# A change to a kernel

A Trainium2 kernel in raw Bass. Each change is traced through the code before it is run; then its result is given, and at the end why.

## The inputs

From the reference program:

~~~python
kernel_name = 'mk_flamingo_gated_d2_seqx_r8_ea9c28'
~~~

The reference program's inputs, by name, type and shape:

~~~text
x: float32 [4, 256, 256]
ctx_1024: float32 [4, 256, 128]
g_xattn: float32 [2]
g_ffn: float32 [2]
L0_xattn_in_proj_w: float32 [256, 128]
L0_xattn_conv_w: float32 [256, 4]
L0_xattn_conv_b: float32 [256]
L0_xattn_x_proj_w: float32 [40, 256]
L0_xattn_dt_proj_w: float32 [256, 8]
L0_xattn_dt_proj_b: float32 [256]
L0_xattn_A_log: float32 [256, 16]
L0_xattn_D: float32 [256]
L0_ffn_gate_w: float32 [14, 256]
L0_ffn_cls_w: float32 [14, 256]
L0_ffn_extra_scale: float32 [14]
L0_ffn_extra_bias: float32 [14]
L0_ffn_wg: float32 [14, 176, 256]
L0_ffn_wu: float32 [14, 176, 256]
L0_ffn_wd: float32 [14, 256, 176]
L0_ffn_sg: float32 [352, 256]
L0_ffn_su: float32 [352, 256]
L0_ffn_sd: float32 [256, 352]
L1_xattn_in_proj_w: float32 [256, 128]
L1_xattn_conv_w: float32 [256, 1, 4]
L1_xattn_conv_b: float32 [256]
L1_xattn_x_proj_w: float32 [40, 256]
L1_xattn_dt_proj_w: float32 [256, 8]
L1_xattn_dt_proj_b: float32 [256]
L1_xattn_A_log: float32 [256, 16]
L1_xattn_D: float32 [256]
L1_ffn_router_w: float32 [16, 256]
L1_ffn_router_bias: float32 [16]
L1_ffn_Wu: float32 [16, 256, 128]
L1_ffn_Wg: float32 [16, 256, 128]
L1_ffn_Wd: float32 [16, 128, 256]
L1_ffn_Su: float32 [1, 256, 256]
L1_ffn_Sg: float32 [1, 256, 256]
L1_ffn_Sd: float32 [1, 256, 256]
~~~

## The kernel

This version passes the check below. Parts that the changes do not touch are left out, as marked.

~~~python
from contextlib import ExitStack
import concourse.bass as bass
from concourse import mybir
import numpy as np
F32 = mybir.dt.float32
BF16 = mybir.dt.bfloat16
F32R = mybir.dt.float32r
U32 = mybir.dt.uint32
ALU = mybir.AluOpType
ACT = mybir.ActivationFunctionType
AX_X = mybir.AxisListType.X
P = 128
NB = 4
UNITS = 2 * NB
L = 256
D = 256
DCTX = 128
NH = D // P
NS = 16
DR = 8
TAPS = 4
NQ = NS // 2
GRP = 32
EXPERTS = (14, 16)
INTER = (176, 128)
SHARED = (352, 256)
PIECE = 256
HIDDEN = tuple(EXPERTS[y] * INTER[y] + SHARED[y] for y in range(2))
NP = tuple(HIDDEN[y] // PIECE for y in range(2))
WIDE = NH * 2 * PIECE
BLOCKS = 4
BT = 2 * L
EPS = 1e-5
SMALL = 16 * 6
GU_BANKS = 3
CONSTS = 5
ROUTER_STEPS = 16
SP_STEPS = 4
AFTER_SOFTPLUS = 6
LAST = {"S": 13, "first": 2 * NP[0] + 1, "L0": 2 * NP[0] + 1, "L1": 2 * NP[1] + 1, "L1 last": 2 * NP[1] + 1,
        "M": 2 * NP[1] + 1}
def scans(now, ahead):
    return [(half, 0, NQ - len(now) + i) for i, half in enumerate(now)] + [
        (half, 1, i) for i, half in enumerate(ahead)]
SCAN = {"S": scans(range(NQ), []), "first": scans([0, 2, 4, 6, 8, 10, 12, 13], [17, 19, 20]),
        "L0": scans([0, 3, 6, 9, 12], [15, 18, 21]), "L1": scans([0, 2, 4, 6, 8], [12, 14, 16]),
        "L1 last": scans([0, 2, 4, 6, 8], []), "M": []}
AHEAD = 3
FETCH = {kind: [(max(half - 1, 0), ahead, q) for half, ahead, q in SCAN[kind]
                if ahead or q != AHEAD or kind in ("S", "first")] +
               [(LAST[kind], 1, AHEAD) for half, ahead, q in SCAN[kind] if (ahead, q) == (1, 0)] for kind in SCAN}
BREP = {kind: [(max(half - (kind not in ['S', 'L1', 'L1 last', 'first']), 0), ahead, q) for half, ahead, q in FETCH[kind]] for kind in SCAN}
B_BY_VECTOR = {"S": [(0, q) for q in range(NQ)], "first": [(0, 0), (0, 1), (0, 2), (0, 6), (0, 7)], "L0": [],
               "L1": [], "L1 last": [], "M": []}
WEIGH = {kind: [(half + (kind != "S"), ahead, q) for half, ahead, q in SCAN[kind]] for kind in SCAN}
LAG = {'S': 1, 'first': 3, 'L0': 2, 'L1': 3, 'L1 last': 3, 'M': 0}
SUM = {kind: [(half + LAG[kind], ahead, q) for half, ahead, q in SCAN[kind]] for kind in SCAN}
GATE = {kind: max([half for half, ahead, q in SUM[kind] if not ahead] + [0]) for kind in SCAN}
TO_TURN = {'S': 1, 'first': 2, 'L0': 1, 'L1': 2, 'L1 last': 2, 'M': 0}
TURN_Y = {kind: GATE[kind] + TO_TURN[kind] for kind in SCAN}
TURN_X = {kind: TURN_Y[kind] + 2 for kind in SCAN}
LOGITS = {kind: TURN_X[kind] + 1 for kind in SCAN}
ROUTE = {kind: LOGITS[kind] + (kind != "S") for kind in SCAN}
BEGIN = {kind: GATE[kind] - 1 if (SCAN[kind] and SCAN[kind][-1][1]) else None for kind in SCAN}
PARTS = {"S": TURN_X["S"], "first": 2 * NP[0] - 1, "L0": 2 * NP[0] - 1, "L1": 2 * NP[1] - 1,
         "L1 last": 2 * NP[1] - 1, "M": None}
PREP = {0: [("conv", 1, 1)], 1: [("conv", 2, 0)], 2: [("proj", 1, 0)], 3: [("conv", 2, 1), ("dt", 1, 0)],
        4: [("conv", 3, 0)], 5: [("proj", 2, 0)], 6: [("conv", 3, 1), ("dt", 2, 0)], 8: [("proj", 3, 0)],
        9: [("dt", 3, 0)]}
EXP_AT, LN_AT = (0, 10), (1, 2)
SOFTPLUS_OUT = {(1, 3 + 2 * (g - 1) + i): [(g, (2 * i, 2 * i + 1))] for g in (1, 2, 3) for i in (0, 1)}
SPLIT_0 = {4: [(0, 0)], 7: [(0, 1)], 11: [(0, 2)]}
SPLIT_1 = {0: [(0, 3)], 2: [(0, 4)], 4: [(0, 5)], 10: [(0, 6)], 11: [(0, 7)], 13: [(0, 8)],
           15: [(0, 9)], 17: [(0, 10)]}
PK, at = {}, 0
for _name, _n in (("conv_b", NH), ("dt_b", NH), ("D", NH), ("A_log", NH * NS), ("xp", NH * P),
                  ("w_in", D), ("w_dt", D)):
    PK[_name] = (at, at + _n)
    at += _n
PKCOLS = at
RW = (2 * EXPERTS[0], EXPERTS[1])
def pieces_before(m, y):
    return NP[0] * m if y == 0 else NP[1] * m + NB * (NP[0] - NP[1])
def segments(y, j):
    out, f = [], j * PIECE
    while f < (j + 1) * PIECE:
        e = min(f // INTER[y], EXPERTS[y])
        end = (j + 1) * PIECE if e == EXPERTS[y] else min((e + 1) * INTER[y], (j + 1) * PIECE)
        out.append((f - j * PIECE, end - j * PIECE, e))
        f = end
    return out
def wait(eng, sem, value):
    if not isinstance(value, int) or value > 0:
        eng.wait_ge(sem, value)
def build(nc, x_in, ctx_in, pack_in, convw_in, gates_in, wide_in, down_in, router_in, rows_in, const_in,
          sel_in, out):
    with ExitStack() as stack:
        def sb(name, shape, dt=F32, on=stack):
            return on.enter_context(nc.sbuf_tensor(name, shape, dt))
        def ps(name, shape):
            return stack.enter_context(nc.psum_tensor(name, shape, F32))
        def sem(name):
            return stack.enter_context(nc.semaphore(name))
        x = sb("x", [P, NB, NH, D])
        down_w = sb("down_w", [P, NP[0], 2 * D])
        ident = sb("ident", [P, P])
        iota = sb("iota", [P, NS])
        sel = sb("sel", [P, 2 * NS], BF16)
        router_w = [sb(f"router_w{y}", [P, NH, RW[y]]) for y in range(2)]
        rows = sb("rows", [P, 2 * EXPERTS[0] + EXPERTS[1]])
        gates = sb("gates", [P, 4])
        gate_f = sb("gate_f", [P, 4])
        a_neg = sb("a_neg", [P, UNITS, NH, NS])
        d_col = sb("d_col", [P, UNITS, NH])
        minus_half = sb("minus_half", [P, NH])
        ones = sb("ones", [P, 1])
        eps = sb("eps", [P, NH])
        pause = sb("pause", [P, 1])
        u = sb("u", [P, NH, UNITS, L])
        delta = sb("delta", [P, NH, UNITS, L])
        bstack = sb("bstack", [P, UNITS, L], BF16)
        du = sb("du", [P, NH, L])
        a_now = sb("a_now", [P, NH, NS])
        decay = sb("decay", [P, 2, NH * 2 * L])
        state = sb("state", [P, 2, NH * 2 * L])
        b_now = sb("b_now", [P, 2, 2, L])
        c_now = sb("c_now", [P, 2, 2, L])
        acc = sb("acc", [P, NH, L])
        stat = [sb(f"{n}_stat", [P, NH, 6]) for n in "zx"]
        mv = [sb(f"{n}_mv", [P, NH, 2]) for n in "zx"]
        rstd = [sb(f"{n}_rstd", [P, NH]) for n in "zx"]
        normed = sb("normed", [P, NH, D])
        z_silu = sb("z_silu", [P, NH, L])
        xn_next = sb("xn_next", [P, NH, L])
        xn_hi = sb("xn_hi", [P, NH, L], F32R)
        xn_lo = sb("xn_lo", [P, NH, L], F32R)
        cw = [sb(f"cw{y}", [P, NH, EXPERTS[y] + 1]) for y in range(2)]
        cw_next = sb("cw_next", [P, NH, max(EXPERTS)])
        lg = sb("lg", [P, NH, 32])
        r_a = sb("r_a", [P, NH, NS])
        r_b = sb("r_b", [P, NH, NS])
        r_e = sb("r_e", [P, NH, NS])
        r_one = sb("r_one", [P, NH])
        r_sum = sb("r_sum", [P, NH])
        top = sb("top", [P, NH, 8])
        top_i = sb("top_i", [P, NH, 8], U32)
        top_f = sb("top_f", [P, NH, 8])
        mask = sb("mask", [P, NH, NS])
        th = sb("th", [P, NH, PIECE])
        hid = sb("hid", [P, 2, NH, PIECE])
        hid_t = sb("hid_t", [P, 2, NH, P])
        with ExitStack() as early:
            sb("place0", [P, 2 * WIDE], on=early)
            convw = [sb(f"convw{y}", [P, TAPS, D], on=early) for y in range(2)]
            w_taps = [sb(f"w_taps{y}", [P, TAPS, D], on=early) for y in range(2)]
            v_th = sb("v_th", [P, NH, BT], on=early)
            v_half = sb("v_half", [P, NH, BT], on=early)
            ctx_t = sb("ctx_t", [P, NB, L + TAPS - 1], on=early)
            pack = [sb(f"pack{y}", [P, PKCOLS], on=early) for y in range(2)]
            half_b = sb("half_b", [P, 2, NH], on=early)
            xdbl = sb("xdbl", [P, BT], on=early)
            rest = sb("rest", [P, BT], on=early)
            mid = sb("mid", [P, BT], BF16, on=early)
            sb("to_place6", [P, 4 * WIDE - NB * (L + TAPS - 1) - 2 * PKCOLS - 2 * NH - 5 * BT // 2], on=early)
            sp_q = sb("sp_q", [P, NH * BT], on=early)
            sp_w = sb("sp_w", [P, BLOCKS, NH * BT], on=early)
            sp_ln = sb("sp_ln", [P, BLOCKS, NH * BT], on=early)
        with ExitStack() as same_place:
            wide_raw = sb("wide_raw", [P, NP[0], 2, WIDE], on=same_place)
        wide_hl = sb("wide_hl", [P, NP[0], 2, WIDE], F32R)
        ps_gu = ps("ps_gu", [P, GU_BANKS, 512])
        ps_t = ps("ps_t", [P, 512])
        ps_out = ps("ps_out", [P, 512])
        ps_b = ps("ps_b", [P, 512])
        ps_c = ps("ps_c", [P, 512])
        ps_x = ps("ps_x", [P, 512])
        small_in = sem("small_in")
        rest_in = sem("rest_in")
        convw_in_s = [sem(f"convw_in{y}") for y in range(2)]
        x_loaded = sem("x_loaded")
        pack_in_s = [sem(f"pack_in{y}") for y in range(2)]
        ctx_in_s = [sem(f"ctx_in{i}") for i in range(2)]
        raw_in = [sem(f"raw_in{j}") for j in range(NP[0])]
        down_in_s = [sem(f"down_in{j}") for j in range(NP[0])]
# ... lines 185 to 212 left out
        dbu_done = sem("dbu_done")
# ... lines 214 to 248 left out
        def pk(y, name):
            a, b = PK[name]
            return pack[y][:, a:b]
        def flat(a):
            return a.rearrange("p b l -> p (b l)")
        def of_block(a, g):
            return a[:, :, 2 * g:2 * g + 2]
        def split_at(k, half):
            at = {0: SPLIT_0, 1: SPLIT_1, NB: {2 * j + 5: [(1, j)] for j in range(NP[1])}}
            return at[k].get(half, []) if k in at else []
        def blocks_for(k):
            return 1 if isinstance(k, int) and k < 2 else BLOCKS
        def nth_split(y, j):
            return NP[0] * y + j
        block = stack.enter_context(nc.Block())
        def times_b(eng, s, q):
# ... lines 265 to 267 left out
            else:
                eng.wait_ge(b_copied, NQ * (s - 1) + q + 1)
                b = b_now[:, q % 2]
            if q == 0:
                eng.wait_ge(du_ready, s + 1)
            wait(eng, acc_done, NQ * s + q - 1)
            eng.tensor_tensor(
                state[:, q % 2].rearrange("p (h i l) -> p h i l", h=NH, i=2),
                du[:].unsqueeze(2).broadcast_to([P, NH, 2, L]),
                b.unsqueeze(1).broadcast_to([P, NH, 2, L]), ALU.mult).then_inc(dbu_done, 1)
        def b_bank(s, q):
            return ps_gu[:, 2] if isinstance(s, int) and s == 0 and q % 2 else ps_b[:]
        def stages(eng, stage):
            stage(0, "S", None, 0)
            stage(1, "first", 0, 0)
            with eng.Fori(2, NB) as k:
                stage(k, "L0", 0, 0)
            stage(NB, "L0", 0, 1)
            with eng.Fori(NB + 1, 2 * NB - 1) as k:
                stage(k, "L1", 1, 1)
            stage(2 * NB - 1, "L1 last", 1, 1)
            stage(2 * NB, "M", 1, None)
        def events(table, kind, half):
            return [(ahead, q) for at, ahead, q in table[kind] if at == half]
        @block.sync
        def _(sp):
            def of_block_pair(y):
                sp.dma_start(pack[y][:], pack_in[y]).then_inc(pack_in_s[y], 16)
                sp.dma_start(convw[y][:], convw_in[y:y + 1, :].broadcast_to([P, TAPS * D]).rearrange(
                    "p (k e) -> p k e", k=TAPS)).then_inc(convw_in_s[y], 16)
                sp.dma_start(ctx_t[:, 2 * y:2 * y + 2], ctx_in[:, 2 * y:2 * y + 2]).then_inc(ctx_in_s[y], 16)
# ... lines 299 to 308 left out
            def raw(y, j):
                sp.dma_start(wide_raw[:, j, 1], wide_in[y][j]).then_inc(raw_in[j], 16)
# ... lines 311 to 326 left out
            def down_again(j):
                sp.wait_ge(down_done, pieces_before(NB - 1, 0) + j + 1)
                sp.dma_start(down_w[:, j], down_in[1][j]).then_inc(down_in_s[j], 16)
# ... lines 330 to 339 left out
        def split_b(eng, g):
            bs = bstack[:, 2 * g:2 * g + 2].rearrange("p b l -> p (b l)")
            n = 4 * g
            eng.wait_ge(xdbl_ready, 2 * g + 2)
            eng.tensor_tensor(rest[:], xdbl[:], bs, ALU.subtract).then_inc(split_step, 1)
            eng.wait_ge(split_step, n + 1)
            eng.tensor_copy(mid[:], rest[:]).then_inc(split_step, 1)
            eng.wait_ge(split_step, n + 2)
            eng.tensor_copy(bs[2 * GRP:3 * GRP], mid[2 * GRP:3 * GRP]).then_inc(split_step, 1)
            eng.wait_ge(split_step, n + 3)
            eng.tensor_tensor(bs[3 * GRP:4 * GRP], rest[3 * GRP:4 * GRP], mid[3 * GRP:4 * GRP],
                              ALU.subtract).then_inc(split_step, 1)
# ... lines 352 to 371 left out
        def _(pool):
# ... lines 373 to 378 left out
            def times_c(s, q):
                pool.wait_ge(scan_done, NQ * s + q + 1)
                pool.wait_ge(c_copied, NQ * s + q + 1)
                pair = state[:, q % 2].rearrange("p (h i l) -> p h i l", h=NH, i=2)
                nc.gpsimd.tensor_tensor(pair, pair, c_now[:, q % 2].unsqueeze(1).broadcast_to([P, NH, 2, L]),
                                        ALU.mult).then_inc(weighted, 1)
            def inverse_std(i, k):
                pool.wait_ge(mv_done[i], NH * (k + 1))
                nc.gpsimd.tensor_tensor(rstd[i][:], mv[i][:, :, 1], eps[:], ALU.add).then_inc(eps_done[i], 1)
                pool.wait_ge(eps_done[i], k + 1)
                nc.gpsimd.tensor_tensor(rstd[i][:], rstd[i][:], minus_half[:], ALU.pow).then_inc(rstd_done[i], 1)
            def stage(k, kind, my, sy):
                for half in range(LAST[kind] + 1):
                    for ahead, q in events(FETCH, kind, half):
                        if (ahead, q) not in B_BY_VECTOR[kind]:
# ... lines 394 to 410 left out
                                                wide_hl[:, j, 0].bitcast(F32),
                                                ALU.subtract).then_inc(wide_lo_done, 1)
            stages(pool, stage)
        @block.scalar
        def _(act):
            act.wait_ge(small_in, SMALL)
            for y in range(2):
                act.wait_ge(pack_in_s[y], 16)
            nc.scalar.activation(gate_f[:], gates[:], ACT.Tanh).then_inc(gate_tanh, 1)
            for y in range(2):
                units = slice(NB * y, NB * y + NB)
                nc.scalar.activation(a_neg[:, units].rearrange("p k h n -> p k (h n)"),
                                     pk(y, "A_log").unsqueeze(1).broadcast_to([P, NB, NH * NS]),
                                     ACT.Exp).then_inc(a_exp, 1)
                nc.scalar.activation(half_b[:, y], pk(y, "conv_b"), ACT.Identity, scale=0.5).then_inc(half_b_ready, 1)
                nc.scalar.activation(d_col[:, units], pk(y, "D").unsqueeze(1).broadcast_to([P, NB, NH]),
                                     ACT.Identity).then_inc(half_b_ready, 1)
            act.wait_ge(half_b_ready, 4)
            def conv_out(g, h):
                act.wait_ge(conv_psum, 2 * g + h + 1)
                if g:
                    act.wait_ge(u_ready, 2 * (g - 1) + h + 1)
                b = half_b[:, g // 2, h:h + 1]
                nc.scalar.activation(v_th[:, h], ps_gu[:, h], ACT.Tanh, bias=b, scale=0.5)
                nc.scalar.activation(v_half[:, h], ps_gu[:, h], ACT.Identity, bias=b,
                                     scale=0.5).then_inc(conv_read, 1)
            def proj_out(g):
                act.wait_ge(xdbl_psum, g + 1)
                if g:
                    act.wait_ge(dt_psum, 2 * g)
                    act.wait_ge(split_step, 4 * g)
                nc.scalar.activation(xdbl[:], ps_out[:], ACT.Identity).then_inc(xdbl_ready, 1)
                nc.scalar.activation(bstack[:, 2 * g:2 * g + 2].rearrange("p b l -> p (b l)"),
                                     ps_out[:], ACT.Identity).then_inc(xdbl_ready, 1)
            def dt_out(g):
                y = g // 2
                for h in range(NH):
                    bank = ps_out if h else ps_t
                    act.wait_ge(dt_psum, 2 * g + h + 1)
                    b = pk(y, "dt_b")[:, h:h + 1]
                    nc.scalar.activation(flat(of_block(delta, g)[:, h]), bank[:], ACT.Relu, bias=b)
                    nc.scalar.activation(sp_w[:, g, h * BT:(h + 1) * BT], bank[:], ACT.Abs,
                                         bias=b).then_inc(dt_read, 1)
            def softplus_exp(g0, g1):
                w = sp_w[:, g0:g1].rearrange("p g f -> p (g f)")
                act.wait_ge(dt_read, 2 * g1)
                nc.scalar.activation(w, w, ACT.Exp, scale=-1.0).then_inc(exp_done, 1)
            def softplus_ln(g0, g1):
                act.wait_ge(exp_done, 1 + (g0 > 0))
                act.wait_ge(const_set, CONSTS)
                nc.scalar.activation(sp_ln[:, g0:g1].rearrange("p g f -> p (g f)"),
                                     sp_w[:, g0:g1].rearrange("p g f -> p (g f)"), ACT.Ln,
                                     bias=ones[:, 0:1]).then_inc(ln_done, 1)
            for h in range(NH):
                conv_out(0, h)
            proj_out(0)
            dt_out(0)
            softplus_exp(0, 1)
            softplus_ln(0, 1)
            conv_out(1, 0)
            def decays(s, q):
                wait(act, scan_done, NQ * s + q - 1)
                if q == 0:
                    act.wait_ge(softplus_step, SP_STEPS * blocks_for(s))
                    act.wait_ge(edge_set, 1)
                    act.wait_ge(a_now_ready, s + 1)
                if not (isinstance(s, int) and s == 0):
                    copy_b(s, q)
                for h in range(NH):
                    for i in range(2):
                        o = (h * 2 + i) * L
                        ins = nc.scalar.activation(decay[:, q % 2, o + 1:o + L], delta[:, h, s, 1:L],
                                                   ACT.Exp, scale=a_now[:, h, 2 * q + i:2 * q + i + 1])
                ins.then_inc(decay_ready, 1)
            def copy_b(s, q):
                act.wait_ge(brep_psum, NQ * s + q + 1)
                wait(act, dbu_done, NQ * s + q - 1)
                nc.scalar.activation(b_now[:, q % 2].rearrange("p i l -> p (i l)"), ps_b[:],
                                     ACT.Identity).then_inc(b_copied, 1)
            def copy_c(s, q):
                act.wait_ge(crep_psum, NQ * s + q + 1)
                wait(act, weighted, NQ * s + q - 1)
                nc.scalar.activation(c_now[:, q % 2].rearrange("p i l -> p (i l)"), ps_c[:],
                                     ACT.Identity).then_inc(c_copied, 1)
            def first_sum(s):
                act.wait_ge(u_ready, 2 * blocks_for(s))
                wait(act, y_psum, s)
                for h in range(NH):
                    nc.scalar.activation(acc[:, h], u[:, h, s], ACT.Identity,
                                         scale=d_col[:, s, h:h + 1]).then_inc(acc_init, 1)
            def stage(k, kind, my, sy):
                m = k - 1
                on, son = my is not None, sy is not None
                base = pieces_before(m, my) if on else 0
                np_ = NP[my] if on else 0
                def tanh(j, t):
                    act.wait_ge(gu_psum, 2 * (base + j) + t + 1)
                    wait(act, hid_done, 2 * base + (2 * (j - 1) + t + 1 if j else 0))
                    nc.scalar.activation(th[:, t], ps_gu[:, (2 * j + t) % GU_BANKS, 0:PIECE], ACT.Tanh,
                                         scale=0.5).then_inc(tanh_done, 1)
                def turn(j):
                    act.wait_ge(hid_psum, base + j + 1)
                    wait(act, down_done, base + j)
                    nc.scalar.activation(hid_t[:].rearrange("p k t n -> p (k t n)"), ps_t[:],
                                         ACT.Identity).then_inc(hid_t_ready, 1)
                for half in range(LAST[kind] + 1):
                    j, t = half // 2, half % 2
                    if j < np_:
                        tanh(j, t)
                    for piece in range(np_):
                        if half == 2 * piece + 3:
                            turn(piece)
                    for ahead, q in events(WEIGH, kind, half):
                        copy_c(k + ahead, q)
                    for ahead, q in events(FETCH, kind, half):
                        decays(k + ahead, q)
                    for ahead, q in events(SUM, kind, half + 1):
                        if q == 0:
                            first_sum(k + ahead)
                    if son and half == 5:
                        act.wait_ge(normed_done[0], NH * (k + 1))
                        wait(act, gated_done, k)
                        nc.scalar.activation(z_silu[:], normed[:], ACT.Tanh, scale=0.5).then_inc(z_tanh, 1)
                    if son and half == TURN_X[kind]:
                        act.wait_ge(xn_psum, k + 1)
                        wait(act, logits_psum, k)
                        wait(act, xn_lo_ready, k)
                        nc.scalar.activation(flat(xn_next[:]), ps_x[:], ACT.Identity).then_inc(xn_next_ready, 1)
                    if son and half == PARTS[kind]:
                        act.wait_ge(xn_next_ready, k + 1)
                        if on:
                            act.wait_ge(gu_psum, 2 * (base + np_))
                        nc.scalar.activation(xn_hi[:], xn_next[:], ACT.Identity).then_inc(xn_hi_ready, 1)
                    if isinstance(k, int):
                        if k == 0:
                            for what, g, h in PREP.get(half, []):
                                if what == "conv":
                                    conv_out(g, h)
                                elif what == "proj":
                                    proj_out(g)
                                else:
                                    dt_out(g)
                        if (k, half) == EXP_AT:
                            softplus_exp(1, BLOCKS)
                        if (k, half) == LN_AT:
                            softplus_ln(1, BLOCKS)
                        for y, sj in split_at(k, half):
                            act.wait_ge(raw_in[sj], 16 * (y + 1))
                            nc.scalar.activation(wide_hl[:, sj, 0], wide_raw[:, sj, 1],
                                                 ACT.Identity).then_inc(wide_hi_done, 1)
                    if not son:
                        continue
                    if half == ROUTE[kind]:
                        if sy == 0:
                            act.wait_ge(logits_done, k + 1)
                            nc.scalar.activation(r_b[:, :, 0:EXPERTS[0]], lg[:, :, EXPERTS[0]:2 * EXPERTS[0]],
                                                 ACT.Tanh, scale=0.5).then_inc(router_tanh, 1)
                        act.wait_ge(router_exp_in, k + 1)
                        nc.scalar.activation(r_e[:, :, 0:EXPERTS[sy]], r_a[:, :, 0:EXPERTS[sy]],
                                             ACT.Exp).then_inc(router_exp, 1)
            stages(act, stage)
        @block.tensor
        def _(pe):
            def conv(g, h):
                y, b0 = g // 2, 2 * (g % 2)
                pe.wait_ge(taps_ready, y + 1)
                pe.wait_ge(ctx_in_s[g % 2], 16)
                if g:
                    pe.wait_ge(conv_read, 2 * (g - 1) + h + 1)
                for k in range(TAPS):
                    mm = pe.matmul(ps_gu[:, h], w_taps[y][:, k, h * P:(h + 1) * P],
                                   ctx_t[:, b0:b0 + 2, k:k + L], start=(k == 0), stop=(k == TAPS - 1))
                mm.then_inc(conv_psum, 1)
            def proj(g):
                y = g // 2
                pe.wait_ge(u_ready, 2 * g + 2)
                pe.wait_ge(pack_in_s[y], 16)
                if g:
                    pe.wait_ge(dt_read, 2 * g)
                for h in range(NH):
                    mm = pe.matmul(ps_out[:], pk(y, "xp")[:, h * P:(h + 1) * P],
                                   flat(of_block(u, g)[:, h]), start=(h == 0), stop=(h == 1))
                mm.then_inc(xdbl_psum, 1)
            def dt(g):
                pe.wait_ge(xdbl_ready, 2 * g + 2)
                for h in range(NH):
                    pe.matmul((ps_out if h else ps_t)[:], pk(g // 2, "w_dt")[0:GRP, h * P:(h + 1) * P], xdbl[0:GRP],
                              start=True, stop=True).then_inc(dt_psum, 1)
            for h in range(NH):
                conv(0, h)
            proj(0)
            dt(0)
            conv(1, 0)
            pe.wait_ge(small_in, SMALL)
            def brep(s, q):
                pe.wait_ge(split_step, 4 * blocks_for(s))
                if isinstance(s, int) and s == 0:
                    wait(pe, dbu_done, q - 1)
                elif q == 0 and isinstance(s, int) and s == 1:
                    pe.wait_ge(dbu_done, NQ)
                else:
                    wait(pe, b_copied, NQ * (s - 1) + q)
                for i in range(2):
                    mm = pe.matmul(b_bank(s, q)[:, i * L:(i + 1) * L],
                                   sel[:, 2 * q + i:2 * q + i + 1].broadcast_to([P, P]),
                                   bstack[:, s, :], start=True, stop=True)
                mm.then_inc(brep_psum, 1)
            def crep(s, q):
                pe.wait_ge(split_step, 4 * blocks_for(s))
                wait(pe, c_copied, NQ * s + q)
                for i in range(2):
                    n = NS + 2 * q + i
                    mm = pe.matmul(ps_c[:, i * L:(i + 1) * L], sel[:, n:n + 1].broadcast_to([P, P]),
                                   bstack[:, s, :], start=True, stop=True)
                mm.then_inc(crep_psum, 1)
            def turn4(bank, src, done):
                for t in range(NH):
                    for h in range(NH):
                        mm = pe.transpose(bank[:, t * D + h * P:t * D + (h + 1) * P],
                                          src[:, h, t * P:(t + 1) * P], ident[:])
                mm.then_inc(done, 1)
            def stage(k, kind, my, sy):
                m = k - 1
                on, son = my is not None, sy is not None
                base = pieces_before(m, my) if on else 0
                np_ = NP[my] if on else 0
                def gate_up(j, t):
                    if j == 0 and t == 0:
                        pe.wait_ge(xn_hi_ready, m + 1)
                        pe.wait_ge(xn_lo_ready, m + 1)
                        wait(pe, hid_done, 2 * base)
                    elif isinstance(k, int) and k == 1 and 2 * j + t == 2:
                        pe.wait_ge(dbu_done, NQ)
                    elif 2 * j + t >= GU_BANKS:
                        pe.wait_ge(hid_done, 2 * (base + j) + t + 1 - GU_BANKS)
                    toks = slice(t * P, (t + 1) * P)
                    if t == 0:
                        pe.wait_ge(wide_lo_done, nth_split(my, j) + 1)
                    prods = [(xn[:, d, toks], wide_hl[:, j, w, d * 2 * PIECE:(d + 1) * 2 * PIECE])
                             for d in range(NH) for xn, w in ((xn_hi, 0), (xn_hi, 1), (xn_lo, 0))]
                    for i, (xn, w) in enumerate(prods):
                        mm = pe.matmul(ps_gu[:, (2 * j + t) % GU_BANKS], xn, w, start=(i == 0), stop=(i == len(prods) - 1))
                    mm.then_inc(gu_psum, 1)
                def turn(j):
                    pe.wait_ge(hid_done, 2 * (base + j) + 2)
                    wait(pe, hid_t_ready, base + j)
                    for blk in range(2):
                        for t in range(NH):
                            o = (blk * 2 + t) * P
                            mm = pe.transpose(ps_t[:, o:o + P], hid[:, j % 2, t, blk * P:(blk + 1) * P], ident[:])
                    mm.then_inc(hid_psum, 1)
                def down_product(j):
                    pe.wait_ge(hid_t_ready, base + j + 1)
                    pe.wait_ge(down_in_s[j], 16 * (my + 1))
                    if j == 0:
                        wait(pe, x_added, m)
                    for t in range(NH):
                        for blk in range(2):
                            mm = pe.matmul(ps_out[:, t * D:(t + 1) * D], hid_t[:, blk, t],
                                           down_w[:, j, blk * D:(blk + 1) * D],
                                           start=(j == 0 and blk == 0 and t == 0),
                                           stop=(j == np_ - 1 and blk == 1 and t == 1), skip_group_check=True)
                    mm.then_inc(down_done, 1)
                def of_s(half):
                    for ahead, q in events(BREP, kind, half):
                        brep(k + ahead, q)
                    for ahead, q in events(SCAN, kind, half):
                        crep(k + ahead, q)
                    if half == TURN_Y[kind]:
                        pe.wait_ge(gated_done, k + 1)
                        wait(pe, logits_done, k)
                        turn4(ps_x, acc, y_psum)
                    if half == TURN_X[kind]:
                        pe.wait_ge(normed_done[1], NH * (k + 1))
                        pe.wait_ge(x_gated, k + 1)
                        turn4(ps_x, normed, xn_psum)
                    if half == LOGITS[kind]:
                        pe.wait_ge(xn_next_ready, k + 1)
                        for t in range(NH):
                            for d in range(NH):
                                mm = pe.matmul(ps_x[:, t * 32:t * 32 + RW[sy]],
                                               xn_next[:, d, t * P:(t + 1) * P], router_w[sy][:, d],
                                               start=(d == 0), stop=(d == 1))
                        mm.then_inc(logits_psum, 1)
                for half in range(LAST[kind] + 1):
                    j, t = half // 2, half % 2
                    if j < np_:
                        gate_up(j, t)
                    for piece in range(np_):
                        if half == 2 * piece + 3:
                            turn(piece)
                    if son:
                        of_s(half)
                    for piece in range(np_):
                        if half == min(2 * piece + 4, LAST[kind]):
                            down_product(piece)
                    if isinstance(k, int) and k == 0:
                        for what, g, h in PREP.get(half, []):
                            if what == "conv":
                                conv(g, h)
                            elif what == "proj":
                                proj(g)
                            else:
                                dt(g)
            stages(pe, stage)
        @block.vector
        def _(dve):
            def taps(y):
                dve.wait_ge(convw_in_s[y], 16)
                dve.wait_ge(pack_in_s[y], 16)
                nc.vector.tensor_tensor(w_taps[y][:], pk(y, "w_in").unsqueeze(1).broadcast_to([P, TAPS, D]),
                                        convw[y][:], ALU.mult).then_inc(taps_ready, 1)
            def silu_conv(g, h):
                dve.wait_ge(conv_read, 2 * g + h + 1)
                nc.vector.scalar_tensor_tensor(out=flat(of_block(u, g)[:, h]), in0=v_th[:, h],
                                               scalar=1.0, in1=v_half[:, h], op0=ALU.add,
                                               op1=ALU.mult).then_inc(u_ready, 1)
            taps(0)
            nc.vector.memset(decay[:].rearrange("p s (g l) -> p (s g) l", l=L)[:, :, 0:1], 0.0).then_inc(edge_set, 1)
            dve.wait_ge(a_exp, 2)
            nc.vector.tensor_scalar(a_neg[:], a_neg[:], -1.0, None, ALU.mult).then_inc(a_ready, 1)
            dve.wait_ge(gate_tanh, 1)
            nc.vector.tensor_scalar(gate_f[:, 0:2], gate_f[:, 0:2], 0.5, None, ALU.mult).then_inc(gate_ready, 1)
            for h in range(NH):
                silu_conv(0, h)
            split_b(nc.vector, 0)
            softplus_end(0, range(SP_STEPS))
            dve.wait_ge(const_set, CONSTS)
            dve.wait_ge(rest_in, 16)
            def hold():
                nc.vector.memset(pause[:], 0.0)
            def stats(i, k, b):
                hold()
                for t in range(NH):
                    nc.vector.bn_stats(stat[i][:, t], x[:, b, t]).then_inc(stat_done[i], 1)
                dve.wait_ge(stat_done[i], NH * (k + 1))
                hold()
                for t in range(NH):
                    nc.vector.bn_aggr(mv[i][:, t], stat[i][:, t]).then_inc(mv_done[i], 1)
            def normalise(i, k, b):
                dve.wait_ge(mv_done[i], NH * (k + 1))
                dve.wait_ge(rstd_done[i], k + 1)
                for t in range(NH):
                    nc.vector.tensor_scalar(normed[:, t], x[:, b, t], mv[i][:, t, 0:1], rstd[i][:, t:t + 1],
                                            ALU.subtract, ALU.mult).then_inc(normed_done[i], 1)
            def router(k, sy, part):
                ne = EXPERTS[sy]
                base = ROUTER_STEPS * k
                step = [0 if part == 0 else (1, 4)[sy == 0]]
                def chain(ins):
                    step[0] += 1
                    ins.then_inc(router_step, 1)
                    dve.wait_ge(router_step, base + step[0])
                def over(a):
                    return a.unsqueeze(2).broadcast_to([P, NH, ne])
                a, e, bt = r_a[:, :, 0:ne], r_e[:, :, 0:ne], r_b[:, :, 0:ne]
                if sy:
                    bt = lg[:, :, 0:ne]
                if part == 0:
                    dve.wait_ge(logits_psum, k + 1)
                    src = ps_x[:, 0:64].rearrange("p (t n) -> p t n", t=NH)[:, :, 0:RW[sy]]
                    nc.vector.tensor_copy(lg[:, :, 0:RW[sy]], src).then_inc(logits_done, 1)
                    dve.wait_ge(logits_done, k + 1)
                    if sy == 0:
                        dve.wait_ge(router_tanh, k + 1)
                        chain(nc.vector.scalar_tensor_tensor(out=bt, in0=bt, scalar=1.0, in1=lg[:, :, ne:2 * ne],
                                                             op0=ALU.add, op1=ALU.mult))
                        chain(nc.vector.scalar_tensor_tensor(out=bt, in0=bt, scalar=0.5, in1=lg[:, :, 0:ne],
                                                             op0=ALU.mult, op1=ALU.mult))
                        chain(nc.vector.scalar_tensor_tensor(out=bt, in0=bt, scalar=-1.0, in1=bt,
                                                             op0=ALU.mult, op1=ALU.max))
                    chain(nc.vector.tensor_reduce(r_one[:], bt, AX_X, ALU.max))
                    nc.vector.tensor_tensor(a, bt, over(r_one[:]), ALU.subtract).then_inc(router_exp_in, 1)
                    return
                dve.wait_ge(router_exp, k + 1)
                if sy == 0:
                    chain(nc.vector.tensor_reduce(r_sum[:], e, AX_X, ALU.add))
                    chain(nc.vector.reciprocal(r_sum[:], r_sum[:]))
                    chain(nc.vector.tensor_tensor(e, e, over(r_sum[:]), ALU.mult))
                    bias, ranked = rows[:, ne:2 * ne], e
                else:
                    bias, ranked = rows[:, 2 * EXPERTS[0]:], bt
                chain(nc.vector.tensor_tensor(a, ranked, bias.unsqueeze(1).broadcast_to([P, NH, ne]), ALU.add))
                hold()
                for t in range(NH):
                    ins = nc.vector.max(top[:, t], r_a[:, t, 0:ne])
                chain(ins)
                hold()
                for t in range(NH):
                    ins = nc.vector.max_index(top_i[:, t], top[:, t], r_a[:, t, 0:ne])
                chain(ins)
                chain(nc.vector.tensor_copy(top_f[:], top_i[:]))
                for t in range(NH):
                    nc.vector.tensor_scalar(mask[:, t, 0:ne], iota[:, 0:ne], top_f[:, t, 0:1], 0.5,
                                            ALU.is_equal, ALU.mult)
                    ins = nc.vector.tensor_scalar(r_a[:, t, 0:ne], iota[:, 0:ne], top_f[:, t, 1:2], 0.5,
                                                  ALU.is_equal, ALU.mult)
                chain(ins)
                mk = mask[:, :, 0:ne]
                chain(nc.vector.tensor_tensor(mk, mk, a, ALU.add))
                if sy == 0:
                    chain(nc.vector.tensor_tensor(e, e, rows[:, 0:ne].unsqueeze(1).broadcast_to([P, NH, ne]),
                                                  ALU.mult))
                    chain(nc.vector.scalar_tensor_tensor(out=cw_next[:, :, 0:ne], in0=e, scalar=1.0, in1=mk,
                                                         op0=ALU.add, op1=ALU.mult))
# ... lines 816 to 822 left out
            def take_weights(s, sy):
                dve.wait_ge(router_step, ROUTER_STEPS * (s + 1))
                nc.vector.tensor_copy(cw[sy][:, :, 0:EXPERTS[sy]], cw_next[:, :, 0:EXPERTS[sy]]).then_inc(cw_ready, 1)
            def begin(s):
                dve.wait_ge(softplus_step, SP_STEPS * blocks_for(s))
                dve.wait_ge(u_ready, 2 * blocks_for(s))
                wait(dve, dbu_done, NQ * s)
                nc.vector.tensor_tensor(du[:], delta[:, :, s], u[:, :, s], ALU.mult).then_inc(du_ready, 1)
                dve.wait_ge(a_ready, 1)
                wait(dve, decay_ready, NQ * s)
                nc.vector.tensor_copy(a_now[:], a_neg[:, s]).then_inc(a_now_ready, 1)
            def scan(s, q):
                dve.wait_ge(dbu_done, NQ * s + q + 1)
                dve.wait_ge(decay_ready, NQ * s + q + 1)
                nc.vector.tensor_tensor_scan(state[:, q % 2], decay[:, q % 2], state[:, q % 2], 0.0,
                                             ALU.mult, ALU.add).then_inc(scan_done, 1)
            def add_up(s, q):
                pair = state[:, q % 2].rearrange("p (h i l) -> p h i l", h=NH, i=2)
                dve.wait_ge(weighted, NQ * s + q + 1)
                if q == 0:
                    dve.wait_ge(acc_init, NH * (s + 1))
                else:
                    dve.wait_ge(acc_done, NQ * s + q)
                nc.vector.tensor_tensor(acc[:], acc[:], pair[:, :, 0], ALU.add).then_inc(acc_first, 1)
                dve.wait_ge(acc_first, NQ * s + q + 1)
                nc.vector.tensor_tensor(acc[:], acc[:], pair[:, :, 1], ALU.add).then_inc(acc_done, 1)
            def stage(k, kind, my, sy):
# ... lines 850 to 852 left out
                np_ = NP[my] if on else 0
                first = isinstance(k, int) and k == 0
                if son:
                    b = k - NB * sy
                def silu_gate(j, t):
                    dve.wait_ge(tanh_done, 2 * (base + j) + t + 1)
                    nc.vector.scalar_tensor_tensor(out=th[:, t], in0=th[:, t], scalar=1.0,
                                                   in1=ps_gu[:, (2 * j + t) % GU_BANKS, 0:PIECE], op0=ALU.add,
                                                   op1=ALU.mult).then_inc(silu_done, 1)
                def hidden(j, t):
                    dve.wait_ge(silu_done, 2 * (base + j) + t + 1)
                    if j == 0:
                        dve.wait_ge(cw_ready, m + 1)
                    wait(dve, hid_psum, base + (j - 1 if j else 0))
                    for f0, f1, e in segments(my, j):
                        ins = nc.vector.scalar_tensor_tensor(
                            out=hid[:, j % 2, t, f0:f1],
                            in0=ps_gu[:, (2 * j + t) % GU_BANKS, PIECE + f0:PIECE + f1],
                            scalar=cw[my][:, t, e:e + 1], in1=th[:, t, f0:f1], op0=ALU.mult, op1=ALU.mult)
                    ins.then_inc(hid_done, 1)
                def gate():
                    dve.wait_ge(z_silu_done, k + 1)
                    dve.wait_ge(acc_done, NQ * (k + 1))
                    nc.vector.scalar_tensor_tensor(out=acc[:], in0=acc[:], scalar=gate_f[:, sy:sy + 1],
                                                   in1=z_silu[:], op0=ALU.mult, op1=ALU.mult).then_inc(gated_done, 1)
                def update_x():
                    dve.wait_ge(y_psum, k + 1)
                    nc.vector.tensor_tensor(x[:, b].rearrange("p t e -> p (t e)"), x[:, b].rearrange("p t e -> p (t e)"),
                                            ps_x[:], ALU.add).then_inc(x_gated, 1)
                    dve.wait_ge(x_gated, k + 1)
                if kind in ("S", "first"):
                    begin(k)
                for half in range(LAST[kind] + 1):
                    j, t = half // 2, half % 2
                    if j < np_:
                        silu_gate(j, t)
                    if son:
                        if half == 1:
# ... lines 891 to 894 left out
                            stats(0, k, b)
                    for ahead, q in events(SCAN, kind, half):
                        if first:
                            times_b(nc.vector, k + ahead, q)
                    if j < np_:
# ... lines 900 to 902 left out
                    for ahead, q in events(SUM, kind, half):
                        if not first:
                            add_up(k + ahead, q)
                    for ahead, q in events(SCAN, kind, half):
                        if (ahead, q) in B_BY_VECTOR[kind] and not first:
                            times_b(nc.vector, k + ahead, q)
                        scan(k + ahead, q)
                    if isinstance(k, int):
                        for g, steps in SOFTPLUS_OUT.get((k, half), []):
                            softplus_end(g, steps)
                    if first and half == 0:
                        taps(1)
                    if first and half == 0:
                        silu_conv(1, 0)
                    if first:
                        for what, g, h in PREP.get(half - 1, []):
                            if what == "conv":
# ... lines 920 to 926 left out
                    for ahead, q in events(SUM, kind, half):
                        if first:
                            add_up(k + ahead, q)
                    if half == GATE[kind]:
# ... lines 931 to 955 left out
def kernel(**inp):
# ... lines 957 to 962 left out
    def halves(a):
        return a.reshape(NH, P, -1).transpose(1, 0, 2)
    def packed(y):
        g = lambda n: v[f"L{y}_xattn_{n}"]
        proj = g("x_proj_w").T
        w_dt = np.concatenate([g("dt_proj_w").T, zeros((P - DR, D), np.float32)], 0)
        parts = [halves(g("conv_b")[:, None]), halves(g("dt_proj_b")[:, None]), halves(g("D")[:, None]),
                 halves(g("A_log")), halves(np.concatenate([proj[:, :DR], zeros((D, GRP - DR), np.float32)] + [proj[:, DR:]] * 3, 1)),
                 g("in_proj_w").T, w_dt]
        return np.ascontiguousarray(np.concatenate([p.reshape(P, -1) for p in parts], 1))
    def expert_weights(gate, up, down):
        n = gate.shape[1] // PIECE
        w = np.stack([gate, up], 1).reshape(NH, P, 2, n, PIECE).transpose(3, 1, 0, 2, 4).reshape(n, P, -1)
        d = down.reshape(n, 2, P, D).transpose(0, 2, 1, 3).reshape(n, P, -1)
        return w, d
# ... lines 978 to 990 left out
    const = np.concatenate([np.eye(P, dtype=np.float32), np.tile(np.arange(NS, dtype=np.float32), (P, 1))], 1)
# ... lines 992 to 1003 left out
    aps = {n: nc.dram_tensor(n, a.shape, _mybir.dt.from_np(a.dtype), kind="ExternalInput").ap()
           for n, a in arrays.items()}
    out = nc.dram_tensor("out", (NB, P, NH, D), _mybir.dt.float32, kind="ExternalOutput").ap()
# ... lines 1007 to 1013 left out
~~~

## The check

Each version is built for the chip and then run in the instruction-level simulator with its race detector on. The run must end, and the outputs must be finite and agree with the reference within bounds. A version can fail by a data race, a semaphore race, a deadlock, NaN or inf, wrong values, a read of memory that it has not written, or a refusal by the build. The simulator fills memory that was never written with NaN and refuses most reads of bytes that still belong to an earlier tile. The race detector takes semaphore waits and drains, with what follows from them, as order. Queue order serves between TensorE's matmuls and transposes, except in the row-tile case below; on another engine it does not order a compute instruction's write after an earlier compute instruction's read, whatever the distance. It also counts as data races, when nothing orders them, two engines on one PSUM bank and 32-partition quadrant, reads included; two matmuls from different row tiles of one tiling mode into one bank and quadrant; and two Pool instructions in which different Q7 cores both read or both write the same 16 partitions, the cores being counted from each operand's start partition. A wait on an engine's compute instruction covers its earlier compute instructions. Most reads of SBUF or PSUM bytes last written under another tensor's name are refused, padding included.

## Change 1, to the kernel above

~~~diff
--- before.py
+++ after.py
@@ -42,7 +42,7 @@
 def scans(now, ahead):
     return [(half, 0, NQ - len(now) + i) for i, half in enumerate(now)] + [
         (half, 1, i) for i, half in enumerate(ahead)]
-SCAN = {"S": scans(range(NQ), []), "first": scans([0, 2, 4, 6, 8, 10, 12, 13], [17, 19, 20]),
+SCAN = {"S": scans(range(NQ), []), "first": scans([0, 2, 5, 7, 9, 11, 13, 14], [17, 19, 20]),
         "L0": scans([0, 3, 6, 9, 12], [15, 18, 21]), "L1": scans([0, 2, 4, 6, 8], [12, 14, 16]),
         "L1 last": scans([0, 2, 4, 6, 8], []), "M": []}
 AHEAD = 3
~~~

### Trace

1. The diff has one hunk, and it alters one table line.
   - `SCAN["first"]` now has present halves [0,2,5,7,9,11,13,14] instead of [0,2,4,6,8,10,12,13]. The ahead halves 17, 19, 20 stay.
   - Derived for stage k=1: FETCH, BREP, WEIGH, SUM, GATE, TURN_Y, TURN_X, LOGITS, ROUTE, BEGIN.
   - Touched, among others: `state`, `decay`, `b_now`, `c_now`, `acc`, `ps_b`, `ps_c`, `ps_x` and their semaphores. No shape changes.

2. Numbers: HIDDEN = 2816 and 2304, so NP = (11, 9) and LAST["first"] = 23.
   - FETCH and BREP: 0,1,4,6,8,10,12,13; ahead 16,18,19,23.
   - WEIGH: 1,3,6,8,10,12,14,15; ahead 18,20,21.
   - SUM: 3,5,8,10,12,14,16,17; ahead 20,22,23.
   - GATE 16→17, BEGIN 15→16, TURN_Y 18→19, TURN_X 20→21, LOGITS 21→22, ROUTE 22→23. PARTS stays 21.

3. Can the state slots still turn over?
   - At half 5 VectorE's `times_b` for q=2 needs acc_done 9, from `add_up(1,0)` at half 3.
   - At half 6 Pool's q=3 needs 10, from half 5.
   - At half 14 q=7 needs 14, from `add_up(1,5)`, also at half 14. The SUM loop under `if not first` stands before the SCAN loop. This closes.

4. Do the broadcasts still order?
   - `crep(1,7)` at half 14 waits c_copied 15, from `copy_c(1,6)` on ScalarE at half 14. That copy needs crep_psum 15, from half 13, so there is no cycle.
   - `brep(1,7)` at half 13 waits b_copied 7, from half 12.
   - `decays(1,7)` at half 13 waits scan_done 14, from the scan at half 11.

5. Does the next unit begin safely?
   - `begin(2)` follows dbu_done 16 and decay_ready 16, met by halves 14 and 13.
   - `times_b(2,0)` needs acc_done 15, from half 16; `times_b(2,1)` needs 16, from half 17.
   - `first_sum(2)` at ScalarE half 19 waits y_psum 2, from `turn4(ps_x, acc, y_psum)` at TensorE half 19. The work ahead of that transpose needs only hid_done 18 and c_copied 17, both from earlier halves. `acc` is therefore ordered by `wait(act, y_psum, s)`.

6. TURN_X now equals PARTS, both 21. ScalarE writes `xn_next`, then waits `xn_next_ready` and gu_psum 22 before `xn_hi`. Product 22 is `gate_up(10,1)`, first in TensorE's half 21. Stage S also has both at 11, so the equality is handled.

7. Pool's `times_b(2,2)` at half 19 needs acc_done 17, from `add_up(2,0)` at VectorE half 20. TURN_Y has moved onto 19, so could `inverse_std(1)` stand behind that wait while VectorE waits for it in `normalise`? That cycle requires normalisation before the SUM loop of half 20. The call sites are left out, so this stays open as a lesser risk.

8. Can the router finish inside the stage?
   - In part 0 VectorE waits `router_tanh`. ScalarE issues that at ROUTE=23, after `turn(10)` and `decays(2,3)`. Their inputs (hid_done 22, scan_done 18, down_done 10) come from halves 21, 19 and 22, so ScalarE gets there.
   - Part 0 ends in `return`; part 1 is a separate call whose line is left out. In passing S, ROUTE and LOGITS are 12 and LAST is 13. No printed table places anything at 13, and S is the one kind exempted from the added half in ROUTE.
   - In the passing kernel ROUTE+1 is 13, 23, 20, 18, 18 for S, first, L0, L1 and L1 last, never above LAST. After the change it is 24, and `range(LAST[kind] + 1)` stops at 23.

9. What follows if part 1 stands one half after ROUTE? The second half of the router for k=1 never issues. `router_step` then falls short of 16*(1+1)=32, so `take_weights` could not pass `dve.wait_ge(router_step, ROUTER_STEPS * (s + 1))` and `cw_ready` is not raised for k=1. Without cw_ready, `hidden` stops and TensorE starves on hid_done. If part 1 is instead tied to LOGITS+1 or LAST, it issues at 23 and `router_step` can reach 32. The left-out line decides.

10. Weighing: no printed line shows a race, since slots and banks keep their waits. The constants leave ROUTE no following half, and the S schedule suggests one is needed. The leading forecast is a hang for want of k=1's `cw_ready`; the Pool wait of step 7 would also be a hang. A pass remains quite possible, its riskiest access being the ahead `acc` write, closed by `wait(act, y_psum, s)`.

Verdict before the run: it deadlocks (chance of passing: 42 in 100).

### Result

The version failed with a semaphore race.

~~~text
SemaphoreRace: DVE (I-5139) waits for semaphore $159 dbu_done >= 11, which can be met by DVE (I-5137) (incremented it to 11) and also by Pool (I-230) (incremented it to 12): on hardware the wait may pass after either.
~~~

## Trying a fix

VectorE's `scan(1,2)` waits for dbu_done 8 + 2 + 1 = 11. VectorE's `times_b(1,2)` supplies 11; Pool's `times_b(1,3)` supplies 12 after b_copied 4 and acc_done 10. Acc_done 10 comes from `add_up(1,1)`, at half 2 + 3 = 5. Before the change q=2 was multiplied and scanned at half 4. The altered `SCAN["first"]` line puts it at 5, where the SUM loop runs first, so Pool's increment is ordered after neither 11 nor the wait. One cure is to issue the product before Pool's first ahead of the sum that releases Pool. Giving q=3 to VectorE does this and keeps the new halves. ROUTE also rose to 23 = LAST; the router's second part likely needs one more half, so `TO_TURN["first"]` becomes 1 and restores ROUTE 22.

~~~diff
--- before.py
+++ after.py
@@ -51,5 +51,5 @@
                [(LAST[kind], 1, AHEAD) for half, ahead, q in SCAN[kind] if (ahead, q) == (1, 0)] for kind in SCAN}
 BREP = {kind: [(max(half - (kind not in ['S', 'L1', 'L1 last', 'first']), 0), ahead, q) for half, ahead, q in FETCH[kind]] for kind in SCAN}
-B_BY_VECTOR = {"S": [(0, q) for q in range(NQ)], "first": [(0, 0), (0, 1), (0, 2), (0, 6), (0, 7)], "L0": [],
+B_BY_VECTOR = {"S": [(0, q) for q in range(NQ)], "first": [(0, 0), (0, 1), (0, 2), (0, 3), (0, 6), (0, 7)], "L0": [],
                "L1": [], "L1 last": [], "M": []}
 WEIGH = {kind: [(half + (kind != "S"), ahead, q) for half, ahead, q in SCAN[kind]] for kind in SCAN}
@@ -57,5 +57,5 @@
 SUM = {kind: [(half + LAG[kind], ahead, q) for half, ahead, q in SCAN[kind]] for kind in SCAN}
 GATE = {kind: max([half for half, ahead, q in SUM[kind] if not ahead] + [0]) for kind in SCAN}
-TO_TURN = {'S': 1, 'first': 2, 'L0': 1, 'L1': 2, 'L1 last': 2, 'M': 0}
+TO_TURN = {'S': 1, 'first': 1, 'L0': 1, 'L1': 2, 'L1 last': 2, 'M': 0}
 TURN_Y = {kind: GATE[kind] + TO_TURN[kind] for kind in SCAN}
 TURN_X = {kind: TURN_Y[kind] + 2 for kind in SCAN}
~~~

VectorE now supplies 9 to 12. Pool's 13 needs acc_done 11, from `add_up(1,2)` at half 8, after the q=3 product and wait at half 7. VectorE's 15 follows its wait for 14, and Pool's 17 follows acc_done 15 at half 16. TURN_Y, TURN_X, LOGITS and ROUTE return to 18, 20, 21 and 22, while GATE stays 17, the spacing L0 uses. The left-out Pool and router call sites remain the risk; a pass is likely. Chance of passing: 82 in 100.

The patched version passed the check.

The run confirms that the two table edits together pass; the patched version was not run on a chip. Giving q=3 to VectorE cures the fault and keeps the new halves. It gives up Pool's share of that product. The `TO_TURN` edit rests on a guess at left-out router lines and shortens the gap from GATE to TURN_Y from two halves to one. No run tested it alone, so its need is unproven.

## Why change 1 failed

For a wait for at least a count, an uncounted increment is safe when it is ordered after the wait, or after the increments that the wait counted. This comes from how the check's race detector judges a semaphore that two engines raise.

Before the change, `times_b(1,2)` and `scan(1,2)` stood at half 4 in VectorE's queue, ahead of `add_up(1,1)`. Pool's release through `acc_done` therefore implied that both were over.

A chip could compute wrong values in the failing version. If Pool's increment lands first, the scan may start before its own product has landed, and the Trainium skill's page "VectorE: DVE Perf Modes" says that DRAIN does not make a same-engine read-after-write safe. The failing version was not run on a chip.

The trace in hindsight. Step 3 counted rightly but stopped short. It wrote "At half 6 Pool's q=3 needs 10, from half 5" and closed the matter as slot turnover. It never asked which engine supplies each count of `dbu_done`. It noted that the SUM loop stands before the SCAN loop, but applied this only to half 14. The printed tables and `B_BY_VECTOR["first"]` made the race visible there.

Step 10's "no printed line shows a race" is therefore false. The hang of steps 8 and 9 rested on a pattern in ROUTE, not on a printed call site, and the failing run reported the race instead. The patched version puts ROUTE back to 22 and TURN_Y back to 18, which removes the premise of that suspicion and of step 7, so its pass neither shows nor excludes either hang.

Step 5's "needs only" is too narrow: `brep(2,2)` also waits `b_copied` 10 and `turn(8)` also waits `hid_t_ready` 8. Both come from earlier halves, so its conclusion stands.

To carry over. When a schedule change moves work whose completion count is shared by two engines, check for each wait that the other engine's next increment is released only after that wait has passed, or after the increments that it counts. Equal halves must be resolved by the order of the loops inside the half.
